# A change to a kernel

A Trainium2 kernel in Tile for eight cores. Each change is traced through the code before it is run; then its result is given, and at the end why.

## The inputs

From the reference program:

~~~python
kernel_name = 'mk_prb_d2_jaxref_r8_5c0f8c'
~~~

The reference program's inputs, by name, type and shape, before any split over the cores:

~~~text
L0_attn_x: bfloat16 [16, 256, 128]
L0_attn_qkv_w: bfloat16 [128, 16, 192]
L0_attn_qkv_b: bfloat16 [16, 192]
L0_attn_out_w: bfloat16 [16, 64, 128]
L0_attn_out_b: bfloat16 [128]
L0_ffn_router_w: bfloat16 [128, 4]
L0_ffn_router_b: bfloat16 [4]
L0_ffn_wq: bfloat16 [4, 128, 128]
L0_ffn_bq: bfloat16 [4, 128]
L0_ffn_wk: bfloat16 [4, 128, 128]
L0_ffn_bk: bfloat16 [4, 128]
L0_ffn_wv: bfloat16 [4, 128, 128]
L0_ffn_bv: bfloat16 [4, 128]
L0_ffn_wo: bfloat16 [4, 128, 128]
L0_ffn_bo: bfloat16 [4, 128]
L1_attn_Wq: bfloat16 [1024, 128]
L1_attn_Wk: bfloat16 [1024, 128]
L1_attn_Wv: bfloat16 [1024, 128]
L1_attn_Wo: bfloat16 [128, 1024]
L1_ffn_W1: bfloat16 [128, 512]
L1_ffn_b1: bfloat16 [512]
L1_ffn_quantum_phases: bfloat16 [512]
L1_ffn_quantum_weights_real: bfloat16 [512]
L1_ffn_quantum_weights_imag: bfloat16 [512]
L1_ffn_W2: bfloat16 [512, 128]
L1_ffn_b2: bfloat16 [128]
~~~

## The kernel

This version passes the check below.

~~~python
import math
from concourse import mybir
import concourse.bass as bass
ACT = mybir.ActivationFunctionType
ALU = mybir.AluOpType
AX = mybir.AxisListType
F32 = mybir.dt.float32
BF16 = mybir.dt.bfloat16
PSUM = bass.MemoryType.PSUM
P = 128
H = 16
NB = 2
NT = 4
EPS = 1e-5
MAGIC = 12582912.0
TWO_PI = 2.0 * math.pi
SOFTCLAMP = 50.0
WAIT = (4, 6)
def input_shard_spec():
    return {"L0_attn_x": (("core_a", "core_b", "hbm"), None, None)}
def nosync(tc, frm, to, why):
    tc.add_manual_dep(
        frm.ins,
        to.ins.name,
        mybir.DependencyInfo(mybir.DependencyClass.NoSync, mybir.DependencyReason.DATA),
        reason=why,
    )
class BankGroup:
    def __init__(self, tc, total):
        self.tc, self.total, self.n, self.last = tc, total, 0, None
    def mm(self, out, lhsT, rhs):
        first, final = self.n == 0, self.n == self.total - 1
        ins = self.tc.nc.tensor.matmul(
            out, lhsT=lhsT, rhs=rhs, start=first, stop=final, skip_group_check=True
        )
        if self.last is not None:
            nosync(self.tc, ins, self.last, "bank group order")
        self.last = ins
        self.n += 1
        return ins
def kernel(tc, ins, outs):
    nc = tc.nc
    ins = {k: v[tuple(slice(None) for _ in v.shape)] for k, v in ins.items()}
    out = outs[0][:, :, :]
    with tc.sbuf_pool(name="fin", bufs=1) as fin:
        res = [fin.tile([P, 2, P], BF16, name=f"res{b}") for b in range(NB)]
        every = [fin.tile([P, 8, 256], BF16, name=f"every{b}") for b in range(NB)]
        ov = out.rearrange("(r b) (p a) e -> b p r (a e)", b=NB, a=2)
        def open_exchange():
            return tc.collective(replica_groups=[list(range(8))], shared_outs=[e[:] for e in every], sems=NB)
        def send(cc, b):
            cc.remote_dma_broadcast_einops(
                every[b][:], res[b][:].rearrange("p a e -> p (a e)"), remote_sem=cc.sems[b],
                repeat="R p f -> S p R f",
            )
        def store(cc, b):
            cc.wait_inc(cc.sems[b], 16, acquire=[every[b][:]])
            nc.sync.dma_start(out=ov[b], in_=every[b][:])
        with tc.manual_schedule(engines={mybir.EngineType.PE, mybir.EngineType.Activation}):
            build(tc, nc, ins, res, open_exchange, send, store)
def build(tc, nc, ins, res, open_exchange, send, store):
    from contextlib import ExitStack
    with ExitStack() as st:
        cst = st.enter_context(tc.sbuf_pool(name="cst", bufs=1))
        wrk = st.enter_context(tc.sbuf_pool(name="wrk", bufs=2))
        ptp = st.enter_context(tc.sbuf_pool(name="ptp", bufs=10))
        ptm = st.enter_context(tc.sbuf_pool(name="ptm", bufs=12))
        sps = st.enter_context(tc.tile_pool(name="sps", bufs=2, space=PSUM))
        prj = st.enter_context(tc.tile_pool(name="prj", bufs=4, space=PSUM))
        onesb = cst.tile([P, P], BF16, name="onesb")
        nc.gpsimd.memset(onesb[:], 1.0)
        idb = cst.tile([P, P], BF16, name="idb")
        nc.gpsimd.affine_select(
            out=idb[:], in_=onesb[:], pattern=[[1, P]], compare_op=ALU.is_equal, fill=0.0, base=0, channel_multiplier=-1
        )
        halfn = cst.tile([P, 2], F32, name="halfn")
        nc.gpsimd.memset(halfn[:], -0.5)
        later = cst.tile([P, P], BF16, name="later")
        nc.gpsimd.memset(later[:], 0.0)
        nc.gpsimd.affine_select(
            out=later[:], in_=later[:], pattern=[[1, P]], compare_op=ALU.is_ge, fill=-1e30, base=0,
            channel_multiplier=-1,
        )
        warm = cst.tile([P, 1], F32, name="warm")
        nc.scalar.activation(warm[:], onesb[:, 0:1], ACT.Exp)
        x = cst.tile([P, NT, P], BF16, name="x")
        xv = ins["L0_attn_x"].rearrange("b (q p) e -> p (b q) e", p=P)
        wqkv = cst.tile([P, 3, H, 64], BF16, name="wqkv")
        def load_qkv(k, h0, h1):
            nc.sync.dma_start(wqkv[:, k, h0:h1, :], ins["L0_attn_qkv_w"][:, h0:h1, 64 * k : 64 * k + 64])
        nc.sync.dma_start(x[:, 0:2], xv[:, 0:2])
        nc.sync.dma_start(x[:, 2:4], xv[:, 2:4])
        R = cst.tile([16, P], BF16, name="R")
        qb = ins["L0_attn_qkv_b"].rearrange("(c hh) (k d) -> k c hh d", hh=2, k=3)
        for i, k in enumerate((0, 2)):
            nc.scalar.dma_start(R[8 * i : 8 * i + 8, :].rearrange("c (hh d) -> c hh d", hh=2), qb[k])
        rw = cst.tile([P, 4], BF16, name="rw")
        nc.scalar.dma_start(rw[:], ins["L0_ffn_router_w"])
        rb = cst.tile([P, 4], BF16, name="rb")
        nc.scalar.dma_start(rb[:], ins["L0_ffn_router_b"].partition_broadcast(P))
        load_qkv(0, 0, 4)
        load_qkv(1, 0, 4)
        load_qkv(2, 0, 8)
        load_qkv(0, 4, 8)
        load_qkv(1, 4, 8)
        load_qkv(2, 8, 16)
        NR = 24
        R2 = cst.tile([NR, P], BF16, name="R2")
        bqv = ins["L0_ffn_bq"].rearrange("e (c h d) -> c h e d", h=4, d=8)
        wm = {}
        for nm in ("wk", "wq", "wv"):
            wm[nm] = cst.tile([P, 4, P], BF16, name=nm)
            nc.sync.dma_start(wm[nm][:], ins["L0_ffn_" + nm].rearrange("e i o -> i e o"))
        load_qkv(0, 8, 16)
        load_qkv(1, 8, 16)
        for c in range(4):
            nc.sync.dma_start(R2[c : c + 1, :].rearrange("o (h e d) -> o h e d", h=4, e=4), bqv[c : c + 1])
        nc.sync.dma_start(R2[4:8, :], ins["L0_ffn_bv"])
        for i, nm in enumerate(["quantum_phases", "quantum_weights_real", "quantum_weights_imag", "b1"]):
            nc.sync.dma_start(R2[8 + 4 * i : 12 + 4 * i, :], ins["L1_ffn_" + nm].rearrange("(c p) -> c p", p=P))
        wo0 = cst.tile([P, 8, P], BF16, name="wo0")
        nc.sync.dma_start(wo0[:], ins["L0_attn_out_w"].rearrange("(c hh) d e -> (hh d) c e", hh=2))
        wom = cst.tile([P, 4, P], BF16, name="wom")
        nc.sync.dma_start(wom[:], ins["L0_ffn_wo"].rearrange("e i o -> i e o"))
        bo5 = cst.tile([8, P], BF16, name="bo5")
        w1n = {}
        w1nat = cst.tile([P, 4, 8, P], BF16, name="QK10")
        for i, nm in enumerate(("Wq", "Wk", "Wv")):
            w1n[nm] = w1nat[:, i]
            nc.sync.dma_start(w1n[nm], ins["L1_attn_" + nm].rearrange("(c p) d -> p c d", p=P))
        w1n["Wo"] = w1nat[:, 3]
        nc.sync.dma_start(w1n["Wo"], ins["L1_attn_Wo"].rearrange("d (c p) -> d c p", p=P))
        wf1 = cst.tile([P, 512], BF16, name="wf1")
        nc.sync.dma_start(wf1[:], ins["L1_ffn_W1"])
        wf2 = cst.tile([P, 4, P], BF16, name="wf2")
        nc.sync.dma_start(wf2[:], ins["L1_ffn_W2"].rearrange("(c p) e -> p c e", p=P))
        b2 = cst.tile([P, P], BF16, name="b2")
        nc.sync.dma_start(b2[:], ins["L1_ffn_b2"].partition_broadcast(P))
        nc.gpsimd.memset(bo5[:], 0.0)
        nc.sync.dma_start(bo5[0:4, :], ins["L0_ffn_bo"])
        nc.sync.dma_start(bo5[4:5, :], ins["L0_attn_out_b"].rearrange("(o e) -> o e", o=1))
        def ln_stats(src, n, nm):
            mv = wrk.tile([P, n, 2], F32, name="mv" + nm)
            for t in range(n):
                bs = wrk.tile([P, 6], F32, name="bs" + nm)
                nc.vector.bn_stats(bs[:], src[t])
                nc.vector.bn_aggr(mv[:, t, :], bs[:])
            return mv
        xT = cst.tile([P, 512], BF16, name="xT")
        xrT = cst.tile([P, 512], BF16, name="xrT")
        RT = cst.tile([P, 16], F32, name="RT")
        RT2 = cst.tile([P, NR], F32, name="RT2")
        rstd = cst.tile([P, NT], F32, name="rstd")
        mean = cst.tile([P, NT], F32, name="mean")
        def inv_std(dst, var):
            ve = wrk.tile([P, 2], F32, name="ve")
            nc.vector.tensor_scalar(ve[:], var, scalar1=EPS, scalar2=None, op0=ALU.add)
            nc.gpsimd.tensor_tensor(dst, in0=ve[:], in1=halfn[:], op=ALU.pow)
        def ln0(b):
            mv = ln_stats([x[:, 2 * b + q, :] for q in range(2)], 2, "0")
            inv_std(rstd[:, 2 * b : 2 * b + 2], mv[:, :, 1])
            ps = prj.tile([P, 256], BF16, name="pj")
            for q in range(2):
                t = 2 * b + q
                xb = wrk.tile([P, P], BF16, name="xb")
                nc.vector.tensor_scalar(
                    xb[:], x[:, t, :], scalar1=mv[:, q, 0:1], scalar2=rstd[:, t : t + 1],
                    op0=ALU.subtract, op1=ALU.mult,
                )
                nc.tensor.transpose(ps[:, q * P : q * P + P], xb[:], idb[:])
            nc.vector.tensor_copy(xT[:, 256 * b : 256 * b + 256], ps[:])
            nc.gpsimd.tensor_copy(mean[:, 2 * b : 2 * b + 2], mv[:, :, 0])
        for b in range(NB):
            ln0(b)
        def columns(dst, src, n):
            rps = prj.tile([P, n], BF16, name="pj")
            nc.tensor.transpose(rps[:], src[:], idb[0:n, 0:n])
            nc.vector.tensor_copy(dst[:], rps[:])
        columns(RT, R, 16)
        wmp = {}
        for nm in ("wq", "wk"):
            wmp[nm] = cst.tile([P, H, 4, 8], BF16, name="p" + nm)
            nc.gpsimd.tensor_copy(wmp[nm][:], wm[nm][:].rearrange("i e (h d) -> i h e d", d=8))
        tie = cst.tile([P, 4, 4], F32, name="tie")
        nc.gpsimd.memset(tie[:], 1.0)
        nc.gpsimd.affine_select(
            out=tie[:], in_=tie[:], pattern=[[1, 4], [-1, 4]], compare_op=ALU.is_gt, fill=0.0, base=0,
            channel_multiplier=0,
        )
        spread = cst.tile([16, 2, 4, 4, 8], BF16, name="spread")
        nc.gpsimd.memset(spread[:], 1.0)
        for j in range(2):
            nc.gpsimd.affine_select(
                out=spread[:, j], in_=spread[:, j], pattern=[[0, 4], [1, 4], [0, 8]], compare_op=ALU.is_equal,
                fill=0.0, base=8 + 4 * j, channel_multiplier=-1,
            )
        ones = cst.tile([P, P], F32, name="ones")
        nc.gpsimd.memset(ones[:], 1.0)
        perm = cst.tile([P, 2, 2, P], F32, name="perm")
        for q in range(2):
            for a in range(2):
                nc.gpsimd.affine_select(
                    out=perm[:, q, a, :], in_=ones[:], pattern=[[-2, P]], compare_op=ALU.is_equal, fill=0.0,
                    base=P * q - a, channel_multiplier=1,
                )
        QT = cst.tile([P, 8, 512], BF16, name="QT")
        KT = cst.tile([P, 8, 512], BF16, name="KT")
        V = {}
        Rall = cst.tile([P, 2, 2, 2, H], F32, name="Rall")
        GROUPS = [(0, 7), (7, 14), (14, 16)]
        def qk0(c):
            for k, dst in ((0, QT), (1, KT)):
                ps = prj.tile([P, 512], F32, name="pj")
                nc.tensor.matmul(
                    ps[:], lhsT=wqkv[:, k, 2 * c : 2 * c + 2, :], rhs=xT[:], start=True, stop=True
                )
                if k == 0:
                    nc.vector.tensor_scalar(
                        dst[:, c, :], ps[:], scalar1=RT[:, c : c + 1], scalar2=None, op0=ALU.add
                    )
                else:
                    nc.scalar.copy(dst[:, c, :], ps[:])
        def vtile(layer, t):
            v = cst.tile([P, H, 65], BF16, name=f"V{t}")
            V[layer, t] = v
            nc.gpsimd.memset(v[:, :, 64:65], 1.0)
            return v
        def v0(t, gs=(0, 1)):
            if 0 in gs:
                vtile(0, t)
            v = V[0, t]
            for g in gs:
                ps = prj.tile([P, 8, 64], F32, name="pj")
                nc.tensor.matmul(
                    ps[:], lhsT=xT[:, t * P : t * P + P], rhs=wqkv[:, 2, 8 * g : 8 * g + 8, :], start=True, stop=True
                )
                nc.scalar.copy(v[:, 8 * g : 8 * g + 8, 0:64], ps[:])
                yield
        def keep_clock(bank):
            nc.tensor.matmul(bank, lhsT=idb[:], rhs=xT[:], start=True, stop=True)
        def scores(layer, b, c):
            return scores_body(layer, b, c)
        def scores_body(layer, b, c):
            S = sps.tile([P, 2, 512], F32, name="S")
            groups = []
            if layer == 1:
                keep_clock(S[:, 0, :])
            for hh in range(2):
                r = slice(64 * hh, 64 * hh + 64)
                if layer == 0:
                    k0 = KT[r, c, b * 256 : b * 256 + 128]
                    k1 = KT[r, c, b * 256 + 128 : b * 256 + 256]
                    q0, q1 = QT[r, c, b * 256 : b * 256 + 256], QT[r, c, b * 256 + 128 : b * 256 + 256]
                else:
                    qk = QK1[b]
                    k0, k1 = qk[r, c, 1, 0:128], qk[r, c, 1, 128:256]
                    q0, q1 = qk[r, c, 0, :], qk[r, c, 0, 128:256]
                gs = BankGroup(tc, 3 if layer == 0 else 2)
                gs.mm(S[:, hh, 0:256], k0, q0)
                gs.mm(S[:, hh, 256:384], k1, q1)
                groups.append(gs)
            if layer == 0:
                for hh in range(2):
                    groups[hh].mm(
                        S[:, hh].rearrange("p (a q) -> p a q", a=4)[:, 0:3:2], idb[:],
                        later[:].unsqueeze(1).broadcast_to([P, 2, P]),
                    )
            PT = ptp.tile([P, 2, 3, P], BF16, name="PT")
            Sv = S[:, :, 0:384]
            Pv = PT[:].rearrange("p a b q -> p a (b q)")
            if layer == 0:
                nc.scalar.activation(Pv, Sv, ACT.Exp, scale=0.125)
            else:
                nc.scalar.activation(Sv, Sv, ACT.Tanh, scale=0.125 / SOFTCLAMP)
                nc.scalar.activation(Pv, Sv, ACT.Exp, scale=SOFTCLAMP)
            if layer == 1:
                dg = PT[:, :, 0:3:2, :]
                nc.gpsimd.affine_select(
                    out=dg, in_=dg, pattern=[[0, 2], [0, 2], [1, P]], compare_op=ALU.is_ge, fill=0.0, base=0,
                    channel_multiplier=-1,
                )
            return PT
        A = {}
        def attn_state(layer, b):
            A[layer, b] = wrk.tile([P, 2, H, 64], BF16, name="A")
        def pv_group(layer, b, g, pts):
            h0, h1 = GROUPS[g]
            n = h1 - h0
            for qt in range(2):
                pv = prj.tile([P, 512], F32, name="pj")
                gr = BankGroup(tc, (1 + qt) * n)
                for h in range(h0, h1):
                    if h == h0 + 4 and qt == 1:
                        yield
                    pt, hh = pts[h // 2], h % 2
                    o = pv[:, 65 * (h - h0) : 65 * (h - h0) + 65]
                    for kt in range(qt + 1):
                        gr.mm(o, pt[:, hh, qt + kt, :], V[layer, 2 * b + kt][:, h, :])
                vw = pv[:, 0 : 65 * n].rearrange("p (h d) -> p h d", d=65)
                rr = Rall[:, layer, b, qt, h0:h1]
                nc.vector.reciprocal(rr, vw[:, :, 64])
                nc.vector.tensor_tensor(
                    A[layer, b][:, qt, h0:h1, :], in0=vw[:, :, 0:64],
                    in1=rr.unsqueeze(2).broadcast_to([P, n, 64]), op=ALU.mult,
                )
                yield
        def attn_T(layer, b, qt, at, c0=0, c1=8):
            n = c1 - c0
            ps = prj.tile([P, n, P], BF16, name="pj")
            a = A[layer, b]
            for c in range(c0, c1):
                nc.tensor.transpose(ps[:, c - c0, :], a[:, qt, 2 * c : 2 * c + 2, :], idb[:])
                if c - c0 == 3:
                    yield
            nc.vector.tensor_copy(at[:, c0:c1, qt, :], ps[:])
            yield
        lgs = cst.tile([P, NT, 4], F32, name="lgs")
        nself, wself, mself = {}, {}, {}
        selT = cst.tile([P, 2, 512], BF16, name="selT")
        wT = cst.tile([16, 512], BF16, name="wT")
        VA = cst.tile([P, NT, H, 4, 9], BF16, name="VA")
        mem = cst.tile([P, NT, 4], F32, name="mem")
        memb = cst.tile([P, NT, 4], BF16, name="memb")
        def router():
            xps = prj.tile([P, 512], BF16, name="pj")
            for t in range(NT):
                nc.tensor.transpose(xps[:, t * P : t * P + P], x[:, t, :], idb[:])
            nc.vector.tensor_copy(xrT[:], xps[:])
            yield
            lp = prj.tile([P, NT + 1, 4], F32, name="pj")
            gr = BankGroup(tc, NT + 1)
            for t in range(NT):
                gr.mm(lp[:, t, :], xrT[:, t * P : t * P + P], rw[:])
            gr.mm(lp[:, NT, :], onesb[:], rw[:])
            cs = wrk.tile([P, 4], F32, name="cs")
            nc.vector.tensor_copy(cs[:], lp[:, NT, :])
            mc = wrk.tile([P, NT, 4], F32, name="mc")
            nc.vector.tensor_tensor(
                mc[:], in0=mean[:].unsqueeze(2).broadcast_to([P, NT, 4]),
                in1=cs[:].unsqueeze(1).broadcast_to([P, NT, 4]), op=ALU.mult,
            )
            nc.vector.tensor_tensor(mc[:], in0=lp[:, 0:NT, :], in1=mc[:], op=ALU.subtract)
            nc.vector.tensor_tensor(
                mc[:], in0=mc[:], in1=rstd[:].unsqueeze(2).broadcast_to([P, NT, 4]), op=ALU.mult
            )
            rbv = rb[:].unsqueeze(1).broadcast_to([P, NT, 4])
            nc.vector.tensor_tensor(lgs[:], in0=mc[:], in1=rbv, op=ALU.add)
            a = lgs[:].unsqueeze(2).broadcast_to([P, NT, 4, 4])
            bb = lgs[:].unsqueeze(3).broadcast_to([P, NT, 4, 4])
            gt = wrk.tile([P, NT, 4, 4], F32, name="gt")
            nc.vector.tensor_tensor(gt[:], in0=a, in1=bb, op=ALU.is_gt)
            eq = wrk.tile([P, NT, 4, 4], F32, name="eq")
            nc.vector.tensor_tensor(eq[:], in0=a, in1=bb, op=ALU.is_equal)
            tv = tie[:].unsqueeze(1).broadcast_to([P, NT, 4, 4])
            nc.vector.tensor_tensor(eq[:], in0=eq[:], in1=tv, op=ALU.mult)
            nc.vector.tensor_tensor(gt[:], in0=gt[:], in1=eq[:], op=ALU.add)
            rk = wrk.tile([P, NT, 4], F32, name="rk")
            nc.vector.tensor_reduce(out=rk[:], in_=gt[:], op=ALU.add, axis=AX.X)
            nc.vector.tensor_scalar(mem[:], rk[:], scalar1=1.5, scalar2=None, op0=ALU.is_lt)
            nc.gpsimd.tensor_copy(memb[:], mem[:])
            mx = wrk.tile([P, NT], F32, name="mx")
            nc.vector.tensor_reduce(out=mx[:], in_=lgs[:], op=ALU.max, axis=AX.X)
            pr = wrk.tile([P, NT, 4], F32, name="pr")
            nc.vector.tensor_tensor(
                pr[:], in0=lgs[:], in1=mx[:].unsqueeze(2).broadcast_to([P, NT, 4]), op=ALU.subtract
            )
            nc.scalar.activation(pr[:], pr[:], ACT.Exp)
            sm = wrk.tile([P, NT], F32, name="sm")
            nc.vector.tensor_reduce(out=sm[:], in_=pr[:], op=ALU.add, axis=AX.X)
            nc.vector.reciprocal(sm[:], sm[:])
            wt = cst.tile([P, NT, 4], F32, name="wt")
            nc.vector.tensor_tensor(
                wt[:], in0=pr[:], in1=sm[:].unsqueeze(2).broadcast_to([P, NT, 4]), op=ALU.mult
            )
            nc.vector.tensor_tensor(wt[:], in0=wt[:], in1=mem[:], op=ALU.mult)
            pc = wrk.tile([P, NT, 4], F32, name="pc")
            nc.gpsimd.memset(pc[:, :, 0:1], 0.0)
            nc.gpsimd.tensor_copy(pc[:, :, 1:2], mem[:, :, 0:1])
            nc.gpsimd.tensor_tensor(pc[:, :, 2:3], in0=mem[:, :, 0:1], in1=mem[:, :, 1:2], op=ALU.add)
            nc.gpsimd.tensor_tensor(pc[:, :, 3:4], in0=pc[:, :, 2:3], in1=mem[:, :, 2:3], op=ALU.add)
            sel = cst.tile([P, 2, NT, 4], F32, name="sel")
            nc.gpsimd.tensor_tensor(sel[:, 1], in0=mem[:], in1=pc[:], op=ALU.mult)
            nc.gpsimd.tensor_tensor(sel[:, 0], in0=mem[:], in1=sel[:, 1], op=ALU.subtract)
            wp = wrk.tile([P, NT, 16], BF16, name="wp")
            nc.gpsimd.memset(wp[:, :, 4:8], 0.0)
            nc.gpsimd.memset(wp[:, :, 4:5], 1.0)
            nc.gpsimd.tensor_copy(
                wp[:, :, 8:16].rearrange("p t (j e) -> p t j e", j=2), sel[:].rearrange("p j t e -> p t j e")
            )
            nc.vector.tensor_copy(wp[:, :, 0:4], wt[:])
            nsel = wrk.tile([P, 2, NT, 4], F32, name="nsel")
            wsl = wrk.tile([P, 2, NT, 4], F32, name="wsl")
            nc.gpsimd.tensor_scalar(nsel[:], sel[:], scalar1=-1.0, scalar2=1.0, op0=ALU.mult, op1=ALU.add)
            for j in range(2):
                nc.gpsimd.tensor_tensor(wsl[:, j], in0=sel[:, j], in1=wt[:], op=ALU.mult)
            for b in range(NB):
                nself[b] = cst.tile([P, 4, 3], F32, name=f"nself{b}")
                wself[b] = cst.tile([P, 4, 3], F32, name=f"wself{b}")
                for j in range(2):
                    for src, dst in ((nsel, nself[b]), (wsl, wself[b])):
                        nc.gpsimd.tensor_copy(dst[:, j : 4 : 2], src[:, j, 2 * b : 2 * b + 2, j : j + 3])
            for t in range(NT):
                nc.gpsimd.tensor_copy(VA[:, t, :, :, 8], memb[:, t, :].unsqueeze(1).broadcast_to([P, H, 4]))
            yield
            wps = prj.tile([16, 512], BF16, name="pj")
            for t in range(NT):
                nc.tensor.transpose(wps[:, t * P : t * P + P], wp[:, t, :], idb[:])
            nc.vector.tensor_copy(wT[:], wps[:])
            yield
            for j in range(2):
                sp = prj.tile([P, 512], F32, name="pj")
                nc.tensor.matmul(
                    sp[:], lhsT=spread[:, j].rearrange("p h e d -> p (h e d)"), rhs=wT[:], start=True, stop=True
                )
                nc.vector.tensor_copy(selT[:, j, :], sp[:])
        B5 = cst.tile([8, P], BF16, name="B5")
        def bias_rows():
            L = wrk.tile([P, 12, 8], BF16, name="L")
            nc.gpsimd.memset(L[:], 0.0)
            nc.gpsimd.tensor_copy(L[:, 0:8, 4], RT[:, 8:16])
            for e in range(4):
                nc.gpsimd.tensor_copy(L[:, 8 + e, e : e + 1], RT2[:, 4 + e : 5 + e])
            bp = prj.tile([8, P], F32, name="pj")
            for i in range(12):
                if i == 6:
                    yield
                nc.tensor.matmul(
                    bp[:], lhsT=L[:, i, :], rhs=wo0[:, i, :] if i < 8 else wom[:, i - 8, :], start=i == 0, stop=i == 11
                )
            nc.vector.tensor_tensor(B5[:], in0=bp[:], in1=bo5[:], op=ALU.add)
            yield
        KM = cst.tile([P, 4, 512], BF16, name="KM")
        QM = cst.tile([P, 4, NB, 2, 256], BF16, name="QM")
        def moe_qk(c):
            for nm in ("wk", "wq"):
                ps = prj.tile([P, 512], F32, name="pj")
                lw = wmp[nm][:, 4 * c : 4 * c + 4].rearrange("i h e d -> i (h e d)")
                nc.tensor.matmul(ps[:], lhsT=lw, rhs=xT[:], start=True, stop=True)
                if nm == "wk":
                    nc.vector.tensor_copy(KM[:, c, :], ps[:])
                    yield
                else:
                    qf = wrk.tile([P, 512], BF16, name="qf")
                    nc.vector.tensor_scalar(
                        qf[:], ps[:], scalar1=RT2[:, c : c + 1], scalar2=None, op0=ALU.add
                    )
                    for j in range(2):
                        nc.gpsimd.tensor_tensor(
                            QM[:, c, :, j, :], in0=qf[:].rearrange("p (b t) -> p b t", b=NB),
                            in1=selT[:, j, :].rearrange("p (b t) -> p b t", b=NB), op=ALU.mult,
                        )
                    yield
        def moe_v(t):
            ps = prj.tile([P, 512], F32, name="pj")
            nc.tensor.matmul(
                ps[:], lhsT=xT[:, t * P : t * P + P], rhs=wm["wv"][:].rearrange("i e o -> i (e o)"), start=True, stop=True
            )
            pv4 = ps[:].rearrange("p (e h d) -> p e h d", e=4, d=8)
            nc.vector.tensor_tensor(
                VA[:, t, :, :, 0:8].rearrange("p h e d -> p e h d"), in0=pv4,
                in1=memb[:, t, :].unsqueeze(2).unsqueeze(3).broadcast_to([P, 4, H, 8]), op=ALU.mult,
            )
            yield
        def moe_scores(b, c, kt, hp):
            return moe_scores_body(b, c, kt, hp)
        def moe_scores_body(b, c, kt, hp):
            S = sps.tile([P, 2, 512], F32, name="S")
            keep_clock(S[:, 0, :])
            for hh in range(2):
                r = slice(32 * (2 * hp + hh), 32 * (2 * hp + hh) + 32)
                nc.tensor.matmul(
                    S[:, hh, :], lhsT=KM[r, c, b * 256 + kt * P : b * 256 + kt * P + P],
                    rhs=QM[r, c, b].rearrange("p j t -> p (j t)"), start=True, stop=True,
                )
            PT = ptm.tile([P, 2, 512], BF16, name="PM")
            nc.scalar.activation(PT[:], S[:], ACT.Exp, scale=0.5)
            return PT
        AM = {}
        Rm = cst.tile([P, NB, 4, 4, 4, 3], F32, name="Rm")
        def moe_pv(b, c, pts):
            if c == 0:
                AM[b] = wrk.tile([P, 4, 3, H, 8], BF16, name="AM")
            pv = prj.tile([P, 4, 4, 32], F32, name="pj")
            gr = BankGroup(tc, 32)
            for h4 in range(4):
                if h4:
                    yield
                hp, hh = divmod(h4, 2)
                for tj in range(4):
                    tt, j = divmod(tj, 2)
                    for kt in range(2):
                        gr.mm(
                            pv[:, h4, tj, 0:27],
                            pts[kt, hp][:, hh, j * 256 + tt * P : j * 256 + tt * P + P],
                            VA[:, 2 * b + kt, 4 * c + h4, j : j + 3, :].rearrange("p e d -> p (e d)"),
                        )
            vw = pv[:, :, :, 0:27].rearrange("p h n (e d) -> p h n e d", d=9)
            dm = wrk.tile([P, 4, 4, 3], F32, name="dm")
            nc.vector.tensor_tensor(
                dm[:], in0=vw[:, :, :, :, 8], in1=nself[b][:].unsqueeze(1).broadcast_to([P, 4, 4, 3]), op=ALU.add
            )
            nc.vector.reciprocal(Rm[:, b, c], dm[:])
            wmx = wrk.tile([P, 4, 4, 3], F32, name="wmx")
            nc.vector.tensor_tensor(
                wmx[:], in0=Rm[:, b, c], in1=wself[b][:].unsqueeze(1).broadcast_to([P, 4, 4, 3]), op=ALU.mult
            )
            for e in range(3):
                nc.vector.tensor_tensor(
                    AM[b][:, :, e, 4 * c : 4 * c + 4, :].rearrange("p n h d -> p h n d"),
                    in0=vw[:, :, :, e, 0:8],
                    in1=wmx[:, :, :, e].unsqueeze(3).broadcast_to([P, 4, 4, 8]), op=ALU.mult,
                )
            yield
        def moe_T(b, tt):
            ps = prj.tile([P, 4, P], F32, name="pj")
            gr = BankGroup(tc, 6)
            for e, j in ((0, 0), (1, 0), (1, 1), (2, 0), (2, 1), (3, 1)):
                gr.mm(ps[:, e, :], AM[b][:, 2 * tt + j, e - j].rearrange("p h d -> p (h d)"), idb[:])
            mt = wrk.tile([P, 4, P], BF16, name="MT")
            nc.vector.tensor_copy(mt[:], ps[:])
            return mt
        x1 = cst.tile([P, NT, P], F32, name="x1")
        def out0(b, qt, at):
            t = 2 * b + qt
            ps = prj.tile([P, P], F32, name="pj")
            nc.tensor.matmul(ps[:], lhsT=wT[0:8, t * P : t * P + P], rhs=B5[:], start=True, stop=False)
            mt = moe_T(b, qt)
            yield
            for c in range(8):
                nc.tensor.matmul(ps[:], lhsT=at[:, c, qt, :], rhs=wo0[:, c, :], start=False, stop=False)
                if c == 3:
                    yield
            yield
            for e in range(4):
                nc.tensor.matmul(ps[:], lhsT=mt[:, e, :], rhs=wom[:, e, :], start=False, stop=e == 3)
            nc.vector.tensor_tensor(x1[:, t, :], in0=ps[:], in1=x[:, t, :], op=ALU.add)
            yield
        W1T = {}
        def w1_prep(nm):
            ps = prj.tile([P, 8, P], BF16, name="pj")
            for c in range(8):
                nc.tensor.transpose(ps[:, c, :], w1n[nm][:, c, :], idb[:])
                if c == 3:
                    yield
            W1T[nm] = cst.tile([P, 8, P], BF16, name="t" + nm)
            nc.scalar.copy(W1T[nm][:], ps[:])
            yield
        x2T = cst.tile([P, 512], BF16, name="x2T")
        def ln1(b):
            mv1 = ln_stats([x1[:, 2 * b + q, :] for q in range(2)], 2, "1")
            r1 = wrk.tile([P, 2], F32, name="r1")
            inv_std(r1[:], mv1[:, :, 1])
            xbs = []
            for q in range(2):
                t = 2 * b + q
                xb = wrk.tile([P, P], BF16, name="xb")
                nc.vector.tensor_scalar(
                    xb[:], x1[:, t, :], scalar1=mv1[:, q, 0:1], scalar2=r1[:, q : q + 1],
                    op0=ALU.subtract, op1=ALU.mult,
                )
                xbs.append(xb)
            for _ in range(WAIT[b]):
                yield
            ps = prj.tile([P, 256], BF16, name="pj")
            for q in range(2):
                t = 2 * b + q
                nc.tensor.transpose(ps[:, q * P : q * P + P], xbs[q][:], idb[:])
                nc.gpsimd.tensor_tensor(x1[:, t, :], in0=x1[:, t, :], in1=b2[:], op=ALU.add)
            nc.vector.tensor_copy(x2T[:, b * 256 : b * 256 + 256], ps[:])
            yield
        QK1 = {}
        def qk1(b, c):
            if c == 0:
                QK1[b] = cst.tile([P, 4, 8, P], BF16, name=f"QK1{b}")[:].rearrange("p a c q -> p (a c q)").rearrange("p (c k t) -> p c k t", c=8, k=2)
            ps = prj.tile([P, 2, 256], F32, name="pj")
            gr = BankGroup(tc, 2)
            for k, nm in ((0, "Wq"), (1, "Wk")):
                gr.mm(ps[:, k, :], W1T[nm][:, c, :], x2T[:, b * 256 : b * 256 + 256])
            nc.vector.tensor_copy(QK1[b][:, c], ps[:])
            yield
        def v1(t):
            v = vtile(1, t)
            for g in range(2):
                ps = prj.tile([P, 8, 64], F32, name="pj")
                nc.tensor.matmul(
                    ps[:], lhsT=x2T[:, t * P : t * P + P],
                    rhs=W1T["Wv"][:, 4 * g : 4 * g + 4, :].rearrange("p c f -> p (c f)"), start=True, stop=True,
                )
                nc.vector.tensor_copy(v[:, 8 * g : 8 * g + 8, 0:64], ps[:])
                yield
        act = cst.tile([P, 4, 512], BF16, name="act")
        fv = cst.tile([P, 8, 4], F32, name="fv")
        th, wr, wi, b1 = (RT2[:, 8 + 4 * i : 12 + 4 * i] for i in range(4))
        v = cst.tile([P, 4 * 512 + 8], F32, name="v")
        sn = cst.tile([P, 4 * 512 + 8], BF16, name="sn")
        s2 = cst.tile([P, 4], F32, name="s2")
        def ffn_prep():
            u = wrk.tile([P, 2, 4], F32, name="fu")
            n = wrk.tile([P, 2, 4], F32, name="fn")
            nc.gpsimd.tensor_scalar(u[:, 0], th, scalar1=1.0 / TWO_PI, scalar2=None, op0=ALU.mult)
            nc.gpsimd.tensor_scalar(u[:, 1], u[:, 0], scalar1=0.25, scalar2=None, op0=ALU.add)
            nc.gpsimd.tensor_scalar(n[:], u[:], scalar1=MAGIC, scalar2=-MAGIC, op0=ALU.add, op1=ALU.add)
            nc.gpsimd.tensor_tensor(u[:], in0=u[:], in1=n[:], op=ALU.subtract)
            nc.gpsimd.tensor_copy(v[:, 2048:2056], u[:].rearrange("p a c -> p (a c)"))
            nc.gpsimd.tensor_scalar(n[:, 0], b1, scalar1=0.1 / TWO_PI, scalar2=None, op0=ALU.mult)
            nc.gpsimd.tensor_tensor(s2[:], in0=u[:, 0], in1=n[:, 0], op=ALU.add)
        act = cst.tile([P, 4, 512], BF16, name="act")
        dgc = cst.tile([P, 4, P], BF16, name="dgc")
        def ffn_angle(c):
            ps = prj.tile([P, 512], F32, name="pj")
            nc.tensor.matmul(ps[:], lhsT=wf1[:, c * P : c * P + P], rhs=x2T[:], start=True, stop=True)
            u = wrk.tile([P, 512], F32, name="u")
            n = v[:, 512 * c : 512 * c + 512]
            nc.vector.tensor_scalar(
                u[:], ps[:], scalar1=0.1 / TWO_PI, scalar2=s2[:, c : c + 1], op0=ALU.mult, op1=ALU.add
            )
            nc.vector.tensor_scalar(n, u[:], scalar1=MAGIC, scalar2=-MAGIC, op0=ALU.add, op1=ALU.add)
            nc.gpsimd.tensor_tensor(n, in0=u[:], in1=n, op=ALU.subtract)
            yield
        def ffn_sin():
            nc.scalar.activation(sn[:], v[:], ACT.Sin, scale=TWO_PI * (1 - 2e-7))
            g = wrk.tile([P, 2, 4], F32, name="fg")
            nc.gpsimd.tensor_tensor(g[:, 0], in0=sn[:, 2052:2056], in1=wr, op=ALU.mult)
            nc.gpsimd.tensor_tensor(g[:, 1], in0=sn[:, 2048:2052], in1=wi, op=ALU.mult)
            nc.gpsimd.tensor_tensor(g[:, 0], in0=g[:, 0], in1=g[:, 1], op=ALU.add)
            nc.gpsimd.tensor_tensor(g[:, 0], in0=g[:, 0], in1=wi, op=ALU.mult)
            for c in range(4):
                nc.vector.tensor_scalar(
                    dgc[:, c, :], idb[:], scalar1=g[:, 0, c : c + 1], scalar2=0.1, op0=ALU.mult, op1=ALU.mult
                )
        def ffn_act(c):
            ps = prj.tile([P, 512], F32, name="pj")
            nc.tensor.matmul(ps[:], lhsT=wf1[:, c * P : c * P + P], rhs=x2T[:], start=True, stop=False)
            nc.tensor.matmul(ps[:], lhsT=dgc[:, c, :], rhs=sn[:, 512 * c : 512 * c + 512], start=False, stop=True)
            nc.vector.tensor_scalar(
                act[:, c, :], ps[:], scalar1=b1[:, c : c + 1], scalar2=0.0, op0=ALU.add, op1=ALU.max
            )
            yield
        class Out1:
            def __init__(self, b, at):
                self.b, self.at = b, at
                self.ps = prj.tile([P, 2, P], F32, name="pj")
                self.gr = BankGroup(tc, 28)
                for a in range(2):
                    for q in range(2):
                        self.gr.mm(self.ps[:, a, :], perm[:, q, a, :], x1[:, 2 * b + q, :])
            def ffn(self):
                for a in range(2):
                    yield
                    for c in range(4):
                        self.gr.mm(self.ps[:, a, :], act[:, c, 256 * self.b + a : 256 * self.b + 256 : 2], wf2[:, c, :])
            def attn(self, c0, c1):
                for a in range(2):
                    for c in range(c0, c1):
                        if c % 4 == 0:
                            yield
                        self.gr.mm(
                            self.ps[:, a, :], self.at[:, c].rearrange("p q t -> p (q t)")[:, a : 256 : 2],
                            W1T["Wo"][:, c, :],
                        )
            def done(self):
                nc.vector.tensor_copy(res[self.b][:], self.ps[:])
        pts, pm, at, o = {}, {}, {}, {}
        def attn_unit(layer, b, c):
            if c == 0:
                attn_state(layer, b)
            if layer == 1:
                need(qk1, b, c)
            pts.setdefault((layer, b), {})[c] = scores(layer, b, c)
        def attn_pv(layer, b, g):
            for t in range(2):
                need(*((v1, 2 * b + t) if layer else (v0, 2 * b + t, (0,) if b == 0 else (0, 1))))
                if layer == b == 0:
                    need(v0, t, (1,))
            yield from pv_group(layer, b, g, pts[layer, b])
        def moe_unit(b, c, k):
            kt, hp = divmod(k, 2)
            need(moe_qk, c)
            pm[b, c, kt, hp] = moe_scores(b, c, kt, hp)
        def moe_pvs(b, c):
            for t in range(2):
                need(moe_v, 2 * b + t)
            yield from moe_pv(b, c, {(kk, hh): pm[b, c, kk, hh] for kk in range(2) for hh in range(2)})
        def turn(layer, b, c0=0, c1=8):
            if c0 == 0:
                at[layer, b] = wrk.tile([P, 8, 2, P], BF16, name="AT")
            for qt in range(2):
                yield from attn_T(layer, b, qt, at[layer, b], c0, c1)
        def finish0(b):
            for q in range(2):
                yield from out0(b, q, at[0, b])
            yield from ln1(b)
        def out_first(b):
            o[b] = Out1(b, at[1, b])
            yield from o[b].ffn()
        def out_rest(b):
            yield from o[b].attn(0, 8)
            o[b].done()
            send(cc, b)
            yield
        class Queue:
            def __init__(self):
                self.items = []
            def add(self, *gens):
                self.items += gens
            def run(self, n=1000):
                while n and self.items:
                    try:
                        next(self.items[0])
                        n -= 1
                    except StopIteration:
                        self.items.pop(0)
        def once(f, *a):
            f(*a)
            yield
        made = {}
        def reg(f, *a):
            made[(f.__name__,) + a] = f(*a)
            return made[(f.__name__,) + a]
        def need(f, *a):
            for _ in made[(f.__name__,) + a]:
                pass
        ea, eb = Queue(), Queue()
        qk0(0)
        ea.add(reg(v0, 0, (0,)), reg(v0, 1, (0,)))
        ea.add(router())
        ea.add(once(columns, RT2, R2, NR), reg(v0, 0, (1,)), reg(v0, 1, (1,)))
        for c in range(8):
            if c + 1 < 8:
                qk0(c + 1)
            attn_unit(0, 0, c)
            if c == 4:
                eb.add(reg(attn_pv, 0, 0, 0), reg(moe_qk, 0))
            if c == 7:
                eb.add(reg(attn_pv, 0, 0, 1), reg(moe_qk, 1))
            ea.run(1)
            eb.run(2)
        ea.run()
        eb.add(reg(attn_pv, 0, 0, 2), reg(moe_v, 0), reg(moe_v, 1), reg(moe_qk, 2), reg(moe_qk, 3))
        eb.add(reg(v0, 2, (0, 1)), reg(v0, 3, (0, 1)), reg(turn, 0, 0), reg(moe_v, 2), reg(moe_v, 3), bias_rows(), once(ffn_prep))
        eb.add(*(w1_prep(nm) for nm in ("Wq", "Wk", "Wv", "Wo")))
        n = 0
        for c in range(4):
            for k in range(4):
                moe_unit(0, c, k)
                ea.run(1)
                eb.run(1)
                if k % 2 == 1:
                    attn_unit(0, 1, n)
                    n += 1
                    ea.run(1)
                    eb.run(1)
                    if n == 5:
                        ea.add(reg(attn_pv, 0, 1, 0))
                    if n == 8:
                        ea.add(reg(attn_pv, 0, 1, 1))
                if c > 0 and k == 0:
                    ea.add(reg(moe_pvs, 0, c - 1))
        moe_unit(1, 0, 0)
        eb.run()
        ea.add(reg(moe_pvs, 0, 3), reg(finish0, 0))
        eb.add(reg(attn_pv, 0, 1, 2))
        for c in range(4):
            for k in range(4):
                if c or k:
                    moe_unit(1, c, k)
                ea.run(2)
                eb.run(1)
                if c > 0 and k == 0:
                    eb.add(reg(moe_pvs, 1, c - 1))
                    if c == 1:
                        eb.add(reg(turn, 0, 1))
            if c == 1:
                ea.add(reg(qk1, 0, 0), reg(qk1, 0, 1), reg(qk1, 0, 2), reg(v1, 0), reg(v1, 1))
        ea.run()
        eb.run()
        with open_exchange() as cc:
            ea.add(reg(moe_pvs, 1, 3), reg(finish0, 1), reg(qk1, 1, 0), reg(qk1, 1, 1), reg(v1, 2), reg(v1, 3))
            eb.add(*(reg(qk1, 0, c) for c in range(3, 8)))
            for c in range(8):
                attn_unit(1, 0, c)
                ea.run(4)
                eb.run(2)
                if c == 4:
                    eb.add(reg(attn_pv, 1, 0, 0))
            ea.run()
            eb.add(*(reg(qk1, 1, c) for c in range(2, 8)))
            ea.add(*(reg(ffn_angle, c) for c in range(4)))
            ea.add(reg(attn_pv, 1, 0, 1), reg(attn_pv, 1, 0, 2), reg(turn, 1, 0))
            for c in range(8):
                attn_unit(1, 1, c)
                if c == 3:
                    ffn_sin()
                    ea.add(*(reg(ffn_act, c) for c in range(4)))
                    ea.add(out_first(0))
                if c == 4:
                    eb.add(reg(attn_pv, 1, 1, 0))
                ea.run(4)
                eb.run(2)
            ea.add(out_rest(0))
            ea.run()
            eb.add(reg(attn_pv, 1, 1, 1), reg(turn, 1, 1, 0, 7), out_first(1))
            eb.run()
            eb.add(o[1].attn(0, 7), reg(attn_pv, 1, 1, 2), reg(turn, 1, 1, 7, 8), o[1].attn(7, 8))
            eb.run()
            o[1].done()
            send(cc, 1)
            for b in range(NB):
                store(cc, b)
~~~

## The check

Each version is built for the chip and then run in the instruction-level simulator with its race detector on. The run must end, and the outputs must be finite and agree with the reference within bounds. A version can fail by a data race, a semaphore race, a deadlock, NaN or inf, wrong values, a read of memory that it has not written, or a refusal by the build. The simulator fills memory that was never written with NaN and refuses most reads of bytes that still belong to an earlier tile. Tile gives a tile its slot at its first write; tiles of one tag take their slots in the order in which the code first writes them, while other ready work may be reordered; a deadlock over slots is found when the kernel is built. The race detector takes semaphore waits and drains, with what follows from them, as order. Queue order serves between TensorE's matmuls and transposes, except in the row-tile case below; on another engine it does not order a compute instruction's write after an earlier compute instruction's read, whatever the distance. It also counts as data races, when nothing orders them, two engines on one PSUM bank and 32-partition quadrant, reads included; two matmuls from different row tiles of one tiling mode into one bank and quadrant; and two Pool instructions in which different Q7 cores both read or both write the same 16 partitions, the cores being counted from each operand's start partition. A wait on an engine's compute instruction covers its earlier compute instructions. Most reads of SBUF or PSUM bytes last written under another tensor's name are refused, padding included.

## Change 1, to the kernel above

~~~diff
--- before.py
+++ after.py
@@ -399,8 +399,6 @@
                 for j in range(2):
                     for src, dst in ((nsel, nself[b]), (wsl, wself[b])):
                         nc.gpsimd.tensor_copy(dst[:, j : 4 : 2], src[:, j, 2 * b : 2 * b + 2, j : j + 3])
-            for t in range(NT):
-                nc.gpsimd.tensor_copy(VA[:, t, :, :, 8], memb[:, t, :].unsqueeze(1).broadcast_to([P, H, 4]))
             yield
             wps = prj.tile([16, 512], BF16, name="pj")
             for t in range(NT):
@@ -413,6 +411,10 @@
                     sp[:], lhsT=spread[:, j].rearrange("p h e d -> p (h e d)"), rhs=wT[:], start=True, stop=True
                 )
                 nc.vector.tensor_copy(selT[:, j, :], sp[:])
+            yield
+            with tc.high_priority(offset=-2000):
+                for t in range(NT):
+                    nc.gpsimd.tensor_copy(VA[:, t, :, :, 8], memb[:, t, :].unsqueeze(1).broadcast_to([P, H, 4]))
         B5 = cst.tile([8, P], BF16, name="B5")
         def bias_rows():
             L = wrk.tile([P, 12, 8], BF16, name="L")
@@ -475,7 +477,7 @@
             PT = ptm.tile([P, 2, 512], BF16, name="PM")
             nc.scalar.activation(PT[:], S[:], ACT.Exp, scale=0.5)
             return PT
-        AM = {}
+        AM, pts, pm, at, o = {}, {}, {}, {}, {}
         Rm = cst.tile([P, NB, 4, 4, 4, 3], F32, name="Rm")
         def moe_pv(b, c, pts):
             if c == 0:
@@ -520,20 +522,29 @@
             nc.vector.tensor_copy(mt[:], ps[:])
             return mt
         x1 = cst.tile([P, NT, P], F32, name="x1")
-        def out0(b, qt, at):
-            t = 2 * b + qt
-            ps = prj.tile([P, P], F32, name="pj")
-            nc.tensor.matmul(ps[:], lhsT=wT[0:8, t * P : t * P + P], rhs=B5[:], start=True, stop=False)
-            mt = moe_T(b, qt)
-            yield
-            for c in range(8):
-                nc.tensor.matmul(ps[:], lhsT=at[:, c, qt, :], rhs=wo0[:, c, :], start=False, stop=False)
-                if c == 3:
-                    yield
-            yield
-            for e in range(4):
-                nc.tensor.matmul(ps[:], lhsT=mt[:, e, :], rhs=wom[:, e, :], start=False, stop=e == 3)
-            nc.vector.tensor_tensor(x1[:, t, :], in0=ps[:], in1=x[:, t, :], op=ALU.add)
+        sums = {}
+        def out0_attn(b):
+            sums[b] = prj.tile([P, 2, P], F32, name="pj"), BankGroup(tc, 26)
+            ps, gr = sums[b]
+            for qt in range(2):
+                t = 2 * b + qt
+                gr.mm(ps[:, qt], wT[0:8, t * P : t * P + P], B5[:])
+                for c in range(8):
+                    gr.mm(ps[:, qt], at[0, b][:, c, qt, :], wo0[:, c, :])
+                    if c % 4 == 3:
+                        yield
+        def out0_moe(b):
+            ps, gr = sums[b]
+            mt = []
+            for qt in range(2):
+                mt.append(moe_T(b, qt))
+                yield
+            for qt in range(2):
+                for e in range(4):
+                    gr.mm(ps[:, qt], mt[qt][:, e, :], wom[:, e, :])
+            nc.vector.tensor_tensor(
+                x1[:, 2 * b : 2 * b + 2, :], in0=ps[:], in1=x[:, 2 * b : 2 * b + 2, :], op=ALU.add
+            )
             yield
         W1T = {}
         def w1_prep(nm):
@@ -660,7 +671,6 @@
                         )
             def done(self):
                 nc.vector.tensor_copy(res[self.b][:], self.ps[:])
-        pts, pm, at, o = {}, {}, {}, {}
         def attn_unit(layer, b, c):
             if c == 0:
                 attn_state(layer, b)
@@ -687,8 +697,7 @@
             for qt in range(2):
                 yield from attn_T(layer, b, qt, at[layer, b], c0, c1)
         def finish0(b):
-            for q in range(2):
-                yield from out0(b, q, at[0, b])
+            yield from out0_moe(b)
             yield from ln1(b)
         def out_first(b):
             o[b] = Out1(b, at[1, b])
@@ -710,6 +719,10 @@
                         n -= 1
                     except StopIteration:
                         self.items.pop(0)
+        def take(gen, n):
+            for _ in range(n):
+                next(gen, None)
+                yield
         def once(f, *a):
             f(*a)
             yield
@@ -721,45 +734,38 @@
             for _ in made[(f.__name__,) + a]:
                 pass
         ea, eb = Queue(), Queue()
+        def pause(n):
+            for _ in range(n):
+                yield
         qk0(0)
-        ea.add(reg(v0, 0, (0,)), reg(v0, 1, (0,)))
-        ea.add(router())
-        ea.add(once(columns, RT2, R2, NR), reg(v0, 0, (1,)), reg(v0, 1, (1,)))
-        for c in range(8):
-            if c + 1 < 8:
-                qk0(c + 1)
-            attn_unit(0, 0, c)
-            if c == 4:
-                eb.add(reg(attn_pv, 0, 0, 0), reg(moe_qk, 0))
-            if c == 7:
-                eb.add(reg(attn_pv, 0, 0, 1), reg(moe_qk, 1))
-            ea.run(1)
-            eb.run(2)
+        rt = router()
+        ea.add(reg(v0, 0, (0,)), reg(v0, 1, (0,)), take(rt, 2), once(columns, RT2, R2, NR))
+        ea.add(reg(v0, 0, (1,)), reg(v0, 1, (1,)), pause(3), take(rt, 1), pause(1), rt)
+        ea.add(reg(moe_qk, 0), reg(moe_qk, 1), reg(moe_v, 0), reg(moe_v, 1))
+        for b in range(NB):
+            for c in range(8):
+                if b == 0 and c + 1 < 8:
+                    qk0(c + 1)
+                attn_unit(0, b, c)
+                if b == 0 and c == 7:
+                    eb.add(*(reg(attn_pv, 0, 0, g) for g in range(3)))
+                    eb.add(reg(v0, 2, (0, 1)), reg(v0, 3, (0, 1)))
+                ea.run(1 + b)
+                eb.run(2)
         ea.run()
-        eb.add(reg(attn_pv, 0, 0, 2), reg(moe_v, 0), reg(moe_v, 1), reg(moe_qk, 2), reg(moe_qk, 3))
-        eb.add(reg(v0, 2, (0, 1)), reg(v0, 3, (0, 1)), reg(turn, 0, 0), reg(moe_v, 2), reg(moe_v, 3), bias_rows(), once(ffn_prep))
+        eb.add(reg(moe_qk, 2), reg(moe_qk, 3), reg(attn_pv, 0, 1, 0), reg(attn_pv, 0, 1, 1), reg(attn_pv, 0, 1, 2))
+        eb.add(bias_rows(), once(ffn_prep), reg(moe_v, 2), reg(moe_v, 3), reg(turn, 0, 0), reg(turn, 0, 1))
         eb.add(*(w1_prep(nm) for nm in ("Wq", "Wk", "Wv", "Wo")))
-        n = 0
         for c in range(4):
             for k in range(4):
                 moe_unit(0, c, k)
                 ea.run(1)
-                eb.run(1)
-                if k % 2 == 1:
-                    attn_unit(0, 1, n)
-                    n += 1
-                    ea.run(1)
-                    eb.run(1)
-                    if n == 5:
-                        ea.add(reg(attn_pv, 0, 1, 0))
-                    if n == 8:
-                        ea.add(reg(attn_pv, 0, 1, 1))
+                eb.run(2)
                 if c > 0 and k == 0:
                     ea.add(reg(moe_pvs, 0, c - 1))
         moe_unit(1, 0, 0)
         eb.run()
-        ea.add(reg(moe_pvs, 0, 3), reg(finish0, 0))
-        eb.add(reg(attn_pv, 0, 1, 2))
+        ea.add(reg(moe_pvs, 0, 3), out0_attn(0), reg(finish0, 0))
         for c in range(4):
             for k in range(4):
                 if c or k:
@@ -768,14 +774,12 @@
                 eb.run(1)
                 if c > 0 and k == 0:
                     eb.add(reg(moe_pvs, 1, c - 1))
-                    if c == 1:
-                        eb.add(reg(turn, 0, 1))
             if c == 1:
                 ea.add(reg(qk1, 0, 0), reg(qk1, 0, 1), reg(qk1, 0, 2), reg(v1, 0), reg(v1, 1))
         ea.run()
         eb.run()
         with open_exchange() as cc:
-            ea.add(reg(moe_pvs, 1, 3), reg(finish0, 1), reg(qk1, 1, 0), reg(qk1, 1, 1), reg(v1, 2), reg(v1, 3))
+            ea.add(reg(moe_pvs, 1, 3), out0_attn(1), reg(finish0, 1), reg(qk1, 1, 0), reg(qk1, 1, 1), reg(v1, 2), reg(v1, 3))
             eb.add(*(reg(qk1, 0, c) for c in range(3, 8)))
             for c in range(8):
                 attn_unit(1, 0, c)
@@ -789,7 +793,7 @@
             ea.add(reg(attn_pv, 1, 0, 1), reg(attn_pv, 1, 0, 2), reg(turn, 1, 0))
             for c in range(8):
                 attn_unit(1, 1, c)
-                if c == 3:
+                if c == 5:
                     ffn_sin()
                     ea.add(*(reg(ffn_act, c) for c in range(4)))
                     ea.add(out_first(0))
@@ -797,6 +801,7 @@
                     eb.add(reg(attn_pv, 1, 1, 0))
                 ea.run(4)
                 eb.run(2)
+            eb.run()
             ea.add(out_rest(0))
             ea.run()
             eb.add(reg(attn_pv, 1, 1, 1), reg(turn, 1, 1, 0, 7), out_first(1))
~~~

### Trace

1. Hunks in order.
   - Router: the four Pool copies into `VA[:, t, :, :, 8]` move to the end of `router()`, behind a new `yield` and `tc.high_priority(offset=-2000)`.
   - `pts, pm, at, o` are created earlier, beside `AM`.
   - `out0` becomes `out0_attn` and `out0_moe`. Both share one `pj` bank `[P, 2, P]` F32 per batch and `BankGroup(tc, 26)`. One VectorE add writes two tiles of `x1`.
   - `finish0` runs only the MoE half. `take` and `pause` are new.
   - The layer-0 schedule is rewritten: the router is split, 16 attention units come in a row, and MoE units follow. This touches tags `PT` (10), `PM` (12), `pj` (4), `S` (2), `A`, `AT` and `MT` (2 each).
   - `out0_attn` is queued before `finish0`. `ffn_sin` moves from c == 3 to c == 5, and an `eb.run()` is added.

2. Does the split router produce everything before it is read? `ea.run(1)` in batch 0 gives: c0 `v0(0,(0,))`, c1 `v0(1,(0,))`, c2 the router to its first yield, c3 to its second, c4 `columns(RT2)`, c5 and c6 `v0(.,(1,))`, c7 the first pause. With `ea.run(2)` in batch 1: c0 has pauses 2 and 3, c1 the `wT` transposes and a pause. At c2 the `selT` matmuls run and yield, then the router resumes, emits the `VA` copies and ends, and `moe_qk(0)` begins. `take` drives the same generator through `next(gen, None)`, so no part runs twice. `selT` and `RT2` are traced before `moe_qk` reads them, and `ea.run()` drains the rest.

3. Can `moe_pv` read column 8 of `VA` unwritten? Its matmul reads `VA[:, 2 * b + kt, 4 * c + h4, j : j + 3, :]`, 27 values including index 8. The copies are traced in batch 1, c2. The first `moe_pvs` is queued only in the MoE loop at c = 1. Priority moves ready work but does not remove the traced dependency. The copies read `memb`, a single `cst` tile, and take no shared slot, so lateness can only delay PE. `moe_v` writes indices 0:8, which are other bytes. The new lines use `tc.high_priority` with a negative offset; its definition is not printed.

4. Does the shared accumulation bank keep its sums? `out0_attn` issues 1 + 8 for each qt, 18 in all; `out0_moe` issues 2 × 4 = 8. The sum is 26, which matches `BankGroup(tc, 26)`. Only matmul 0 has `start`. The Trainium skill's PSUM page says that clears the whole bank's bits over the written quadrants, and a later matmul without it overwrites where the bit is clear. Columns 128..255 for qt 1 therefore start by overwriting at matmul 9 and then add. The tile is 1 KiB of one bank. `moe_T` and other groups have their own bank, so none clears these bits. The K = 8 matmuls both sit at row 0, so they share a row tile. The K = 128 ones span the whole array in another tiling mode, so the counted row-tile race does not arise.

5. Is the final add legal? `ps[:]` is `[P, 2, P]` in PSUM, `x[:, 2b:2b+2, :]` is in SBUF and has that shape, and the output is F32 SBUF. There is one PSUM tensor input. It follows matmul 26 and precedes `ln1` in tracing.

6. Does ten-slot `PT` lock PE and Activation, both held in program order? Batch 0 uses tiles 1 to 8. At c7 the three `attn_pv` items are queued and `eb.run(2)` issues group 0's qt 0 and the first half of qt 1, which finishes heads 0 to 3, thus PT 0 and 1. Batch 1, c0 takes tile 9, then group 0 ends and group 1's qt 0 runs; c1 takes tile 10 and finishes group 1. c2 takes tile 11 with at least PT 0 already released by earlier PE work. After c2 group 2 is finished too, so all eight tiles of batch 0 are released and seven slots are free for tiles 12 to 16. The V tiles needed, `v0(0)` and `v0(1)` with both halves, were issued by c6, so their Activation copies stand before any exp that waits for a slot.

7. Layer 1's ninth and later `PT` tiles: all batch-1 layer-0 readers run in `eb`, which is drained by `eb.run()` after `moe_unit(1, 0, 0)`. The `ffn_sin` move puts Sin after exp 14 of layer 1. `attn_pv(1, 0, 0)` and `(1, 0, 1)` are issued before that (9 yields of `ea` are through by c3), so slots are free. The four `ffn_angle` yields go at c0, so `v` is written before Sin. `ffn_act` follows Sin in tracing.

8. `PM`, 12 slots, with a slower `ea.run(1)`: `moe_pvs(0,0)` is queued after c1 k0, by then 5 tiles; its steps run at c1 k1, k2, k3 and c2 k0. Tile 13 is written at c3 k0, when the first four are already read. At `moe_unit(1,0,0)`, tile 17, eight have been released, so nine are live. Then `ea.run(2)` finishes group 2 at k1 and group 3 at k3, while tiles 18 to 20 make at most 12 live. Later `moe_pvs(1, c-1)` go at one step per unit, the same pace as in batch 0.

9. `pj`, four banks: with `sums[b]` open, could open groups fill the pool? `ea` holds `sums` alone plus a `moe_T` bank that a VectorE copy frees. `eb` holds at most one open group (`moe_pv` or `attn_pv`). `need` drains `qk1` banks that are freed at once. The worst is three, leaving a fourth. `o[0]` opens only after the `ffn_act` items, when `sums` are closed; the added `eb.run()` finishes `attn_pv(1,1,0)` before `out_rest(0)`.

10. `MT`: two tiles are written before any is read by `wom` matmuls, and the tag has two slots; batch 1's pair waits for batch 0's reads, which are earlier in PE order. `AT`: `turn(0,0)` and `turn(0,1)` fill two slots; `at[1,0]` is written after `out0_attn(0)`, which is long issued. `at[1,1]` follows `out0_attn(1)`, issued by the `ea.run(4)` calls of the first loop in the exchange. `A[1,0]` follows `turn(0,0)`.

11. Names: `at[0, b]` is filled by `turn` in `eb` before `out0_attn(0)` is queued. `B5` comes from `bias_rows` in that same drained queue. Keys `("v0", 2, (0, 1))` and the `attn_pv` keys are registered. `n` is dropped only at the outer level, where no closure used it. Layer-1 `V` and `QK10` reuse follows the last readers, since `eb.run()` comes first.

12. Weighing: no fault was followed to an end. The riskiest new access is the long-held `sums` bank joined with `moe_pv`'s late `VA` read; `BankGroup(tc, 26)` with its matching count closes the first, and tracing order closes the second. What remains is the unprinted priority call and a tight `PM` count. The forecast is a pass.

Verdict before the run: it passes the check (chance of passing: 86 in 100).

### Result

The version passed the check.

## Why change 1 passed

A near version read memory that it had not written, or went out of bounds:

~~~text
concourse.bass_interp.WorkerFailure: Worker process crashed during simulation: 1 (exit code 1), 2 (exit code 1), 3 (exit code 1), 4 (exit code 1), 5 (exit code 1), 6 (exit code 1), 7 (exit code 1), 8 (exit code 1)
Worker 1 raised RuntimeError: Attempt to read data for sbuf tensor selT_257 (id: 59) accessed memory that's uninitialized
(The other workers' errors are in this exception's `raised`, and on stderr.)
~~~

From that version to this one (the hunks that bear on the fault; 6 others are left out):

~~~diff
--- before.py
+++ after.py
@@ -735,4 +742,5 @@
         ea.add(reg(v0, 0, (0,)), reg(v0, 1, (0,)), take(rt, 2), once(columns, RT2, R2, NR))
         ea.add(reg(v0, 0, (1,)), reg(v0, 1, (1,)), pause(3), take(rt, 1), pause(1), rt)
+        ea.add(reg(moe_qk, 0), reg(moe_qk, 1), reg(moe_v, 0), reg(moe_v, 1))
         for b in range(NB):
             for c in range(8):
@@ -741,8 +749,7 @@
                 attn_unit(0, b, c)
                 if b == 0 and c == 7:
-                    eb.add(reg(attn_pv, 0, 0, 0), reg(moe_qk, 0))
-                    eb.add(reg(attn_pv, 0, 0, 1), reg(moe_qk, 1), reg(attn_pv, 0, 0, 2))
-                    eb.add(reg(v0, 2, (0, 1)), reg(v0, 3, (0, 1)), reg(moe_v, 0), reg(moe_v, 1))
-                ea.run(1)
+                    eb.add(*(reg(attn_pv, 0, 0, g) for g in range(3)))
+                    eb.add(reg(v0, 2, (0, 1)), reg(v0, 3, (0, 1)))
+                ea.run(1 + b)
                 eb.run(2)
         ea.run()
~~~

Dependencies follow the order in which the Python code traces instructions, and `cst` tile `selT` has one writer, the router's last matmul stage. The likeliest break is `moe_qk` multiplying `qf` by `selT[:, j, :]` before that stage is traced.

Here `ea` is first in, first out: `take(rt, 1), pause(1), rt` is queued first, then `reg(moe_qk, 0), reg(moe_qk, 1)`. With `ea.run(1 + b)`, batch 1 goes: c0 two pauses; c1 `wT` and the last pause; c2 `selT`, the `VA` copies and the `wk` half of `moe_qk(0)`; c3 the `wq` half, which reads `selT`. `moe_qk` 2 and 3 join `eb` only after `ea.run()`.

The near version put `reg(moe_qk, 0)` in `eb`, behind the three steps of `attn_pv(0, 0, 0)`, and ran `ea.run(1)`. Two of those steps go at c7 of batch 0. Batch 1's c0 traces the third and the `wk` half, c1 the `wq` half. `selT` is written only at c4. Its message names `selT_257` as uninitialized; in the printed code only that `wq` multiply reads `selT`. The rule, a read of unwritten memory, comes from the check and the message; the order comes from the code.

On a chip. No chip run of this version is shown, and a pass in the simulator leaves that open.

The trace in hindsight. Step 2 decided it by placing `selT` ahead of `moe_qk(0)`.

Step 8 is false twice. "eight have been released, so nine are live": three steps of `moe_pvs(0, 2)` have also read both `hp` 0 tiles for the last time, so ten and seven. "finishes group 2 at k1 and group 3 at k3": the loop runs `ea.run(2)` at c0 k0 too, so k0 and k2. The 12-slot bound stands.

Step 9, "the added `eb.run()` finishes `attn_pv(1,1,0)`": its three steps go two at c4 and one at c5, so it had already finished.

The unprinted `tc.high_priority` call stayed a doubt in steps 3 and 12; the pass settles it for the simulator.

To carry over. When generators move between work queues, step each queue by hand and confirm that the producer's write is traced before the consumer's read; a shared first-in, first-out queue with the producer ahead fixes that order, as long as no `need` runs the consumer first.
